# Merged hi/lo passes in the per-batch low-rank projection, wider stationary slices in the LoRA-B products, and one ScalarE reordering for batch 1

A Trainium2 kernel in raw Bass, reviewed for correctness before it was run.

## The reference

~~~python
import numpy as np
import jax
import jax.numpy as jnp
def _softmax(x, axis=-1):
    return jax.nn.softmax(x, axis=axis)
def _gelu(x):
    return jax.nn.gelu(x, approximate=True)
def _silu(x):
    return jax.nn.silu(x)
def _sigmoid(x):
    return jax.nn.sigmoid(x)
def _layernorm(x, axis=-1, eps=1e-05):
    m = jnp.mean(x, axis=axis, keepdims=True)
    v = jnp.var(x, axis=axis, keepdims=True)
    return (x - m) / jnp.sqrt(v + eps)
def _scatter_add(tgt, idx, src, axis=0):
    return tgt.at[idx].add(src)
def _segment_sum(src, seg, n):
    return jax.ops.segment_sum(src, seg, n)
kernel_name = 'mk_cond_resid_d2_seqx_r4_ffe75e'
def setup_inputs(seed: int=0):
    np.random.seed(seed)
    _w = jnp.asarray
    def _rec_inputs():
        import jax
        import jax.numpy as jnp
        _rk = jax.random.key(seed)
        x = -0.000125 + 0.9999 * jax.random.normal(jax.random.fold_in(_rk, 1), (8, 256, 1024), jnp.float32)
        _lenS = 256 - jax.random.randint(jax.random.fold_in(_rk, 7), (8,), 0, max(1, 256 // 4) + 1, jnp.int32)
        _lenS2 = 256 - jax.random.randint(jax.random.fold_in(_rk, 8), (8,), 0, max(1, 256 // 4) + 1, jnp.int32)
        itok_B_0_2 = jax.random.randint(jax.random.fold_in(_rk, 11), (8,), 0, 3, jnp.int32)
        itok_B_0_23 = jax.random.randint(jax.random.fold_in(_rk, 12), (8,), 0, 24, jnp.int32)
        return (x, itok_B_0_2, itok_B_0_23)
    x, itok_B_0_2, itok_B_0_23 = _rec_inputs()
    def _L0_cond_setup():
        import jax, jax.numpy as jnp
        import numpy as np
        B, S, D_IN, D_OUT = (4, 512, 1024, 1024)
        R, NUM_LABELERS = (32, 5)
        LORA_SCALING = 16 / 32
        key = jax.random.key(seed)
        k1, k2, k3, k4, k5 = jax.random.split(key, 5)
        x = jax.random.normal(k1, (B, S, D_IN), dtype=jnp.float32)
        labeler_index = jax.random.randint(k2, (B,), 0, NUM_LABELERS, dtype=jnp.int64)
        W = jax.random.normal(k3, (D_OUT, D_IN), dtype=jnp.float32) * 0.02
        lora_A = jax.random.normal(k4, (NUM_LABELERS, D_IN, R), dtype=jnp.float32) * 0.02
        lora_B_w = jax.random.normal(k5, (D_OUT, R), dtype=jnp.float32) * 0.02
        return {'x': x, 'labeler_index': labeler_index, 'W': W, 'lora_A': lora_A, 'lora_B_w': lora_B_w}
    _L0_cond_all = _L0_cond_setup()
    _L0_cond_in = {k: v for k, v in _L0_cond_all.items() if k in ('W', 'lora_A', 'lora_B_w')}
    del _L0_cond_all
    def _L1_cond_setup():
        import jax, jax.numpy as jnp
        import numpy as np
        R = 16
        ALPHA = 32
        SCALING = ALPHA / R
        SLOTS = 32
        IN_F = 1024
        OUT_F = 1024
        B, T = (8, 256)
        key = jax.random.key(seed)
        k1, k2, k3, k4, k5, k6 = jax.random.split(key, 6)
        x = jax.random.normal(k1, (B, T, IN_F), dtype=jnp.float32)
        adapter_mapping = jax.random.randint(k2, (B,), 0, SLOTS, dtype=jnp.int32)
        W = jax.random.normal(k3, (OUT_F, IN_F), dtype=jnp.float32) * 0.02
        b = jax.random.normal(k4, (OUT_F,), dtype=jnp.float32) * 0.02
        lora_As = jax.random.normal(k5, (SLOTS, IN_F, R), dtype=jnp.float32) * 0.02
        lora_Bs = jax.random.normal(k6, (SLOTS, R, OUT_F), dtype=jnp.float32) * 0.02
        return {'x': x, 'adapter_mapping': adapter_mapping, 'W': W, 'b': b, 'lora_As': lora_As, 'lora_Bs': lora_Bs}
    _L1_cond_all = _L1_cond_setup()
    _L1_cond_in = {k: v for k, v in _L1_cond_all.items() if k in ('W', 'b', 'lora_As', 'lora_Bs')}
    del _L1_cond_all
    return {'x': x, 'itok_B_0_2': itok_B_0_2, 'itok_B_0_23': itok_B_0_23, 'L0_cond_W': _L0_cond_in['W'], 'L0_cond_lora_A': _L0_cond_in['lora_A'], 'L0_cond_lora_B_w': _L0_cond_in['lora_B_w'], 'L1_cond_W': _L1_cond_in['W'], 'L1_cond_b': _L1_cond_in['b'], 'L1_cond_lora_As': _L1_cond_in['lora_As'], 'L1_cond_lora_Bs': _L1_cond_in['lora_Bs']}
def reference(x, itok_B_0_2, itok_B_0_23, L0_cond_W, L0_cond_lora_A, L0_cond_lora_B_w, L1_cond_W, L1_cond_b, L1_cond_lora_As, L1_cond_lora_Bs):
    import jax
    import jax.numpy as jnp
    def _L0_cond_ref(x, labeler_index, W, lora_A, lora_B_w):
        import jax, jax.numpy as jnp
        import numpy as np
        B, S, D_IN, D_OUT = (4, 512, 1024, 1024)
        R, NUM_LABELERS = (32, 5)
        LORA_SCALING = 16 / 32
        base = jnp.einsum('bsi,oi->bso', x, W)
        labelers_A = lora_A[labeler_index]
        low = jnp.einsum('bsi,bir->bsr', x, labelers_A)
        delta = jnp.einsum('bsr,or->bso', low, lora_B_w) * LORA_SCALING
        return base + delta
    def _L1_cond_ref(x, adapter_mapping, W, b, lora_As, lora_Bs):
        import jax, jax.numpy as jnp
        import numpy as np
        R = 16
        ALPHA = 32
        SCALING = ALPHA / R
        SLOTS = 32
        IN_F = 1024
        OUT_F = 1024
        B, T = (8, 256)
        base_out = jnp.einsum('bti,oi->bto', x, W) + b
        A = lora_As[adapter_mapping]
        Bm = lora_Bs[adapter_mapping]
        lora_h = jnp.einsum('bti,bir->btr', x, A)
        lora_out = jnp.einsum('btr,bro->bto', lora_h, Bm)
        return base_out + lora_out * SCALING
    x = x + _L0_cond_ref(x, itok_B_0_2, L0_cond_W, L0_cond_lora_A, L0_cond_lora_B_w)
    x = x + _L1_cond_ref(x, itok_B_0_23, L1_cond_W, L1_cond_b, L1_cond_lora_As, L1_cond_lora_Bs)
    return x
_drawn_inputs = setup_inputs
def setup_inputs(seed=0):
    import zlib
    import numpy as np
    out = dict(_drawn_inputs(seed))
    spreads = {}
    factors = {'L1_cond_b': 5.047}
    for name, (base, spread) in spreads.items():
        noise = np.random.default_rng([zlib.crc32(name.encode()), seed]).standard_normal(out[name].shape)
        drawn = base * np.exp(spread * noise) if base else spread * noise
        out[name] = jnp.asarray(drawn.astype(out[name].dtype))
    for name, factor in factors.items():
        out[name] = (out[name] * factor).astype(out[name].dtype)
    return out
~~~

## The kernel before

This version passed the check below.

Parts that the change does not touch are left out, as marked.

~~~python
from contextlib import ExitStack
import concourse.bass as bass
from concourse import mybir
ACT = mybir.ActivationFunctionType
ALU = mybir.AluOpType
BF16 = mybir.dt.bfloat16
F32 = mybir.dt.float32
F32R = mybir.dt.float32r
B, T, D, RA, RB, NL, NS = 8, 256, 1024, 32, 16, 5, 32
S0, S1 = 0.5, 2.0
K = D // 128
H = K // 2
U = RA + RB
NWARM = 7
class Order:
    def __init__(self, names):
        self.names = list(names)
        self.at = {n: i + 1 for i, n in enumerate(self.names)}
        assert len(self.at) == len(self.names)
PIECES = [(0, 256), (256, 512)]
def loads():
    out = []
# ... lines 23 to 30 left out
def lora_kernel(nc, xT, w0, w1T, la, lb, las, lbs, bias, i0, i1, out):
# ... lines 32 to 51 left out
    act_prog += h([("B21", 0, 1)]) + [("HP", 1)]
    dve_prog += [("HP", 0)] + l_([("B21", 0, 1)]) + [("LP", 0), ("LP", 1)]
    for k in range(1, H):
        act_prog += h([("B21", k, k + 1), ("A12", k, k + 1)])
        if k == H - 1:
            dve_prog += [("I", "B11", 0), ("I", "A11", 0)]
        dve_prog += l_([("B21", k, k + 1), ("A12", k, k + 1)])
    for k in range(H):
        act_prog += h([("B11", k, k + 1), ("A11", k, k + 1)])
        if k + 1 < H:
            dve_prog += [("I", "B11", k + 1), ("I", "A11", k + 1)]
        dve_prog += l_([("B11", k, k + 1), ("A11", k, k + 1)])
    act_prog += [("WH",), ("MZ", 0), ("MZ", 1), ("MZ", 2), ("MZ", 3), ("A1H",), ("WN",)]
    dve_prog += [("WL",)]
    for k in range(H):
# ... lines 67 to 69 left out
        if k == 0:
            dve_prog += [("A1L",)]
        dve_prog += [("S4", k), ("T4", k)] + l_([("S2", k, k + 1), ("T2", k, k + 1)])
        if k == 1:
            dve_prog += [("M11", i) for i in range(H)]
            act_prog += [("GTS", 0), ("T0",), ("BC",), ("BT", 0)]
    for k in range(H):
        act_prog += h([("T1", k, k + 1), ("S1", k, k + 1)])
        dve_prog += l_([("T1", k, k + 1), ("S1", k, k + 1)])
    dve_prog += [("T3", k) for k in range(H)] + [("A1D",), ("WS",)]
    for k in range(H):
        act_prog += h([("S3", k, k + 1)]) + ([("T1",)] if k == 0 else []) + h([("T3", k, k + 1)])
        dve_prog += l_([("S3", k, k + 1), ("T3", k, k + 1)])
        if k in (0, 1):
            act_prog += [("U2s", 2 * k), ("U2s", 2 * k + 1)]
    act_prog += h(two("A22")) + [("A1DH",), ("WSH",), ("P5s", 0), ("P5s", 1)] + h([("B22", 0, 2)])
    act_prog += [("P5s", 2), ("P5s", 3)] + h([("B22", 2, 4)])
    dve_prog += l_(two("A22")) + [("A1DL",), ("WSL",)] + l_(two("B22"))
    dve_prog += [("BR", 0), ("TT",), ("TU",), ("TM",)]
    act_prog += h(two("M11")) + [("TMH",), ("B1H",)] + h(two("S4") + two("T4")) + [("BQ", 0, q) for q in (1, 2, 3)]
    dve_prog += l_(two("M11")) + [("TML",), ("B1L",)] + [("M22", i) for i in range(H)] + l_(two("S4") + two("T4"))
    act_prog += h([("M22", 0, 2)]) + [("BT", 1)] + h([("M22", 2, 4)]) + [("GTS", 1)] + [("BQ", 1, q) for q in (1, 2, 3)]
    dve_prog += l_([("M22", 0, 2)]) + [("BR", 1)] + l_([("M22", 2, 4)]) + [("RG", g, c) for c in range(2) for g in range(2)]
    act_prog += [("xH", 0, 0)] + [("GR", j) for j in range(2)] + [("BH",), ("xH", 0, 1), ("aH", 0), ("gH", 0), ("RH", 0)]
    act_prog += [("RC", 0, g) for g in range(4)]
    dve_prog += [("xL", 0, 0), ("M12", 0), ("xL", 0, 1), ("SA", 0, 1), ("aL", 0), ("SA", 0, 3), ("gL", 0), ("BL",)]
    for i in range(H):
        dve_prog += ([("M12", i)] if i > 0 else []) + ([("SA", 0, 2)] if i == 0 else [("SA", 0, 4)] if i == 1 else l_([("V1", i - 2, i - 1)]))
        dve_prog += [("V1", i), ("V3", i)] + ([("RL", 0)] if i == 1 else [])
        act_prog += h([("V1", i, i + 1)])
        act_prog += h([("M21", 0, 1)] if i == 1 else [("M21", 1, 2), ("M21", 2, 3)] if i == 2 else [])
    act_prog += [("SH", 0, 1)] + h([("V3", 0, 2)]) + [("SH", 0, 2)] + h(two("V2")) + h([("V3", 2, 4)])
    dve_prog += l_([("V1", 2, 3)]) + [("SL", 0, 1)] + l_([("V1", 3, 4), ("V3", 0, 2)]) + [("SL", 0, 2)] + l_(two("V2"))
    act_prog += [("SH", 0, 3), ("SH", 0, 4), ("E1", 0)] + h([("M21", 3, 4)]) + [("UH", 0), ("E2", 0)]
    dve_prog += l_([("V3", 2, 4)]) + [("SL", 0, 3), ("SL", 0, 4)] + l_(one("M21")) + [("V4", i) for i in range(H)]
    dve_prog += [("UT", 0), ("U2", 0), ("UL", 0)] + l_([("V4", 0, 2)])
    act_prog += h(two("V4")) + [("xH", 1, 0), ("E3", 0), ("aH", 1), ("gH", 1), ("xH", 1, 1)]
    dve_prog += [("C22a", 0)] + [("UC", 0, g) for g in range(4)] + l_([("V4", 2, 4)]) + [("xL", 1, 0), ("xL", 1, 1)]
    dve_prog += [("aL", 1), ("gL", 1), ("C11", 0), ("C22b", 0), ("C12", 0)]
    act_prog += [("SH", 1, n) for n in range(1, 5)] + [("E4", 0), ("UH", 1), ("E1", 1), ("RH", 1)]
    dve_prog += [("SL", 1, n) for n in range(1, 5)] + [("UT", 1), ("U2", 1), ("UL", 1), ("RL", 1)]
    dve_prog += [("UC", 1, g) for g in range(4)]
    for b in range(1, B):
        more = b + 1 < B
        act_prog += [("E1", b)] if b > 1 else []
        act_prog += [("RC", b, g) for g in range(4)]
        if more:
            act_prog += [("aH", b + 1), ("gH", b + 1), ("xH", b + 1, 0), ("E2", b), ("xH", b + 1, 1)]
            dve_prog += [("aL", b + 1), ("gL", b + 1), ("xL", b + 1, 0), ("xL", b + 1, 1)]
        else:
            act_prog.append(("E2", b))
        act_prog.append(("E3", b))
        dve_prog.append(("C22a", b))
        if more:
            act_prog += [("UH", b + 1)] + [("SH", b + 1, n) for n in range(1, 5)]
            dve_prog += [("UT", b + 1), ("U2", b + 1), ("UL", b + 1)]
        dve_prog += [("C11", b), ("C22b", b)]
        if more:
            dve_prog += [("SL", b + 1, n) for n in range(1, 4)]
        act_prog.append(("E4", b))
        dve_prog.append(("C12", b))
        if more:
            act_prog.append(("RH", b + 1))
            dve_prog += [("SL", b + 1, 4), ("RL", b + 1)] + [("UC", b + 1, g) for g in range(4)]
    act_at, dve_at = Order(act_prog).at, Order(dve_prog).at
    H_at = {(n[1], k): v for n, v in act_at.items() if n[0] == "H" for k in range(n[2], n[3])}
    L_at = {(n[1], k): v for n, v in dve_at.items() if n[0] == "L" for k in range(n[2], n[3])}
    H_at["A12", 0], L_at["A12", 0] = act_at["HP", 1], dve_at["LP", 1]
    XBANK, ZBANK, YBANK, DBANK, UBANK = (5, 1), 6, 7, 0, 4
    ctx = ExitStack()
    with ctx:
        sem = lambda n: ctx.enter_context(nc.semaphore(n))
        base = -(-nc.sbuf_base // 64) * 64
        arena = ctx.enter_context(nc.sbuf_tensor("arena", [128, (nc.sbuf_usable_end - base) // 4 - 16], F32))
        def at(name, shape, dt, offset):
            return nc.alloc_sbuf_tensor_at(name, [128] + shape, dt, offset=base + offset)
        oR = {q: 8192 * n for n, q in enumerate(("A11", "B12", "A21", "A22", "B11", "B22", "A12", "B21"))}
        raw = {q: at("r" + q, [H, 512], F32, o) for q, o in oR.items()}
        oS = {s: 65536 + 16384 * n for n, s in enumerate("abcdef")}
        slots = {s: at("s" + s, [2, H, 512], F32R, o) for s, o in oS.items()}
        low = {s: at("low" + s, [H, 512], F32, oS[s] + 8192) for s in "ef"}
        oQ = 65536 + 6 * 16384
        assert base + oQ + 48952 <= nc.sbuf_usable_end - 64
        MM11 = at("MM11", [2, H, 512], F32R, oR["A11"])
        MM21 = at("MM21", [2, H, 512], F32R, oR["A12"])
        SH = at("SH", [4, 2, H, 128], F32R, oS["e"])
        zo = [at(f"zo{n}", [512], F32, oR["A21"] + 2048 * i) for i, n in enumerate(("11", "12", "22", "21"))]
        Rg = at("Rg", [2, D], F32, oR["B11"])
        G = at("G", [K, B * RB], F32, oR["B22"])
        R = at("R", [D], F32R, oR["B22"] + 4096)
        ones = at("ones", [T], F32, oR["B22"] + 4096)
        M11 = at("M11", [H, 512], F32, oQ)
        warm = at("warm", [512], BF16, oQ)
        scrap = at("scrap", [16], F32, oQ + 1024)
        A1 = at("A1", [2, K, B * RB], F32R, oQ + 8192)
        A1d = at("A1d", [2, H, B * RB], F32R, oQ + 16384)
        B1 = at("B1", [2, D], F32R, oQ + 20480)
        gts = at("gts", [D], F32, oQ + 28672)
        rawB1 = at("rawB1", [D], F32, oR["B11"])
        W = at("W", [K, 96], F32R, oQ + 32768)
        Ws = at("Ws", [H, 96], F32R, oQ + 35840)
        Wn = at("Wn", [H, 96], F32R, oQ + 37376)
        rawA1 = at("rawA1", [B, K, RB], F32, oQ + 38912)
        Brep = at("Brep", [D], F32, oQ + 38912)
        Tm = at("Tm", [B, RA], F32, oQ + 43008)
        THL = at("THL", [2, B, RA], F32R, oQ + 44032)
        rawB0 = at("rawB0", [K, RA], F32, oQ + 44032)
        Bh = at("Bh", [512], F32, oQ + 20480)
        t0 = at("t0", [256], F32, oQ + 43008)
        t1 = at("t1", [2, 128], F32, oQ + 30720)
        Tt = at("Tt", [RA], F32, oQ + 48704)
        Bt = at("Bt", [512], F32, oQ + 46080)
        ident = at("ident", [128], F32, oQ + 48128)
        mask = at("mask", [B], F32, oQ + 48640)
        mk = at("mk", [1], F32, oQ + 48832)
        braw = at("braw", [D], F32, oR["B21"])
        bhl = at("bhl", [2, D], F32R, oR["A12"])
        xraw = at("xraw", [K, T], F32, oQ + 8192)
        X1 = at("X1", [2, H, T], F32R, oQ + 16384)
        X2 = [at("X20", [2, H, T], F32R, oQ + 24576), at("X21", [2, H, T], F32R, oQ)]
        slot = at("slot", [K, 128], F32R, oQ + 32768)
        STA = [at(f"STA{i}", [T], F32R, oQ + 36864 + 1536 * i) for i in range(2)]
        STC = [at(f"STC{i}", [128], F32R, oQ + 37888 + 1536 * i) for i in range(2)]
        RC = at("RC", [512], F32R, oQ + 39936)
        Rraw = at("Rraw", [D], F32, oQ + 42496)
        rawA0 = at("rawA0", [K, RA], F32, oQ + 46592)
        tmp = at("tmp", [T], F32, oQ + 47616)
        HOME = {"A12": "b", "B21": "d", "A11": "a", "B11": "c", "S2": "e", "T2": "f", "S3": "a", "T3": "f", "S1": "c",
                "A22": "d", "B22": "e", "T1": "b", "S4": "a", "T4": "b", "M22": "c", "V1": "f", "V2": "b", "V3": "a",
                "V4": "d"}
        FROM = {"S3": "A11", "T3": "B12", "S1": "A21", "T1": "B11", "S4": "A12", "T4": "B21", "M22": "A22", "V3": "A21",
                "V4": "A22"}
        def home(q):
            return {"M11": MM11, "M21": MM21}[q] if q in ("M11", "M21") else slots[HOME[q]]
        def source(q, lo, hi):
            if q in ("S2", "V1"):
                return low["e" if q == "S2" else "f"][:, lo:hi, :]
            if q == "T2":
                return low["f"][:, lo:hi, :]
            if q in ("M11", "V2"):
                return M11[:, lo:hi, :]
            if q == "M21":
                return bank[lo][:, :].unsqueeze(1)
            return raw[FROM.get(q, q)][:, lo:hi, :]
        bank = [ctx.enter_context(nc.psum_tensor(f"bank{i}", [128, 512], F32)) for i in range(8)]
        s_pe, s_act, s_dve = sem("s_pe"), sem("s_act"), sem("s_dve")
# ... lines 216 to 223 left out
        pool_prog = ["id0", "ident", "mk0", "mk1", "mask", "wz", "mka", "mkb", "mkc", "tz"]
        pool_prog += ["slot", "RC", "ones", "v0"]
        pool_prog += [("SA", b, n) for b in range(1, B) for n in (1, 3, 2, 4)]
        pool_at = Order([n for n in pool_prog if n != "v0"]).at
# ... lines 228 to 231 left out
        def _(eng):
# ... lines 233 to 243 left out
            eng.memset(Ws[:, :, 0:RA].bitcast(F32), 0.0)
            eng.memset(W[:, :, 0:RA].bitcast(F32), 0.0).then_inc(s_pool, 1)
            eng.memset(mk[:, :], -1.0).then_inc(s_pool, 1)
            eng.wait_ge(s_pool, pool_at["mka"])
# ... lines 248 to 255 left out
            for b in range(B):
                eng.dma_start(rawA1[:, b, :, :], las[bass.ds(ia1[b], 1), :, :, :].rearrange(
                    "o p k r -> p (o k) r")).then_inc(d_A1, 16)
            def add(name, k, o, i):
                eng.dma_start(o, i, accum_op=ALU.add).then_inc(d_sum[name, k], 16)
            for k in range(H):
                if k > 1:
# ... lines 263 to 272 left out
            def load_v(b):
                if b >= 1:
                    eng.wait_ge(s_dve, dve_at["RL", b - 1])
                    eng.wait_ge(s_act, act_at["RC", b - 1, 3])
                for o in (96, 112):
# ... lines 278 to 284 left out
            for op in pool_prog[10:]:
# ... lines 286 to 317 left out
                ins.then_inc(s_pool, 1)
        def xhl(b, half, p, k, c):
            return (X1 if half == 0 else X2[b % 2])[:, p, k, c]
        def s_raw(n):
# ... lines 322 to 324 left out
        def _(eng):
# ... lines 326 to 345 left out
            def load_x(b):
                if b >= 1:
                    eng.wait_ge(s_dve, dve_at["SL", b - 1, 4])
                else:
                    eng.wait_ge(s_pe, pe_at["GTa",])
                eng.dma_start(xraw[:, :, :], xT[b]).then_inc(d_x, 16)
            def load_r(b):
                g, q = divmod(b, 4)
                if b >= 1:
                    eng.wait_ge(s_dve, dve_at["RL", b - 1])
                else:
                    eng.wait_ge(s_dve, dve_at["RG", 1, 1])
# ... lines 358 to 398 left out
        def _(eng):
# ... lines 400 to 419 left out
            def wait_home(q, lo, hi):
# ... lines 421 to 423 left out
                if q in last:
                    eng.wait_ge(s_pe, pe_at[last[q]])
                elif q == "M11":
                    eng.wait_ge(s_dve, max(L_at["S3", k] for k in range(lo, hi)))
# ... lines 428 to 430 left out
            for op in act_prog:
# ... lines 432 to 529 left out
                elif k == "xH":
# ... lines 531 to 536 left out
                    elif b == 1:
                        eng.wait_ge(s_dve, dve_at["V4", H - 1])
                    else:
                        eng.wait_ge(s_pe, pe_at["P4", b - 2])
                    ins = copy(xhl(b, h, 0, slice(0, H), slice(0, T)), xraw[:, H * h:H * (h + 1), :])
                elif k == "aH":
                    b = op[1]
                    eng.wait_ge(d_a0, 16 * (b + 1))
                    if b == 0:
                        eng.wait_ge(s_pool, pool_at["slot"])
                    else:
                        eng.wait_ge(s_pe, pe_at["U", b - 1])
# ... lines 549 to 581 left out
        def _(eng):
            def rest(o, i, h):
                return eng.tensor_tensor(o, i, h.bitcast(F32), ALU.subtract)
            for op in dve_prog:
# ... lines 586 to 705 left out
                elif k == "TM":
                    eng.wait_ge(s_dve, dve_at["TU",])
                    eng.wait_ge(s_pool, pool_at["mask"])
                    ins = eng.tensor_tensor(Tm[:, :, :], Tt[:, :].unsqueeze(1).to_broadcast([128, B, RA]),
                                            mask[:, :].unsqueeze(2).to_broadcast([128, B, RA]), ALU.mult)
                elif k == "TML":
                    eng.wait_ge(s_act, act_at["TMH",])
                    ins = rest(THL[:, 1, :, :], Tm[:, :, :], THL[:, 0, :, :])
                elif k == "BR":
                    c = op[1]
                    eng.wait_ge(s_act, act_at["BT", c])
                    if c == 0:
                        eng.wait_ge(s_dve, dve_at["A1DL",])
                        eng.tensor_tensor(Brep[0:32, 0:512], Bh[0:32, :], Bt[0:32, :], ALU.add).then_inc(s_dve, 1)
                        continue
                    ins = eng.scalar_tensor_tensor(out=Brep[0:32, 512 * c:512 * (c + 1)], in0=bank[5][0:32, :],
                                                   scalar=S0, in1=Bt[0:32, :], op0=ALU.mult, op1=ALU.add)
                elif k == "RG":
                    _, g, c = op
                    eng.wait_ge(s_pe, pe_at["TB", g, c])
                    eng.wait_ge(s_act, act_at["BQ", c, 3])
                    ins = eng.tensor_tensor(Rg[:, g, 512 * c:512 * (c + 1)], bank[4 + 2 * g + c][:, :],
                                            Brep[:, 512 * c:512 * (c + 1)], ALU.add)
                elif k == "RL":
                    eng.wait_ge(s_act, act_at["RH", op[1]])
                    eng.wait_ge(s_pool, pool_at["mkc"])
                    ins = eng.scalar_tensor_tensor(out=R[64:128, :], in0=R[64:128, :].bitcast(F32), scalar=mk[64:128, 0:1],
                                                   in1=Rraw[64:128, :], op0=ALU.mult, op1=ALU.add)
                elif k == "BL":
                    eng.wait_ge(s_act, act_at["BH",])
                    ins = rest(bhl[0:1, 1, :], braw[0:1, :], bhl[0:1, 0, :])
                elif k == "xL":
                    _, b, h = op
                    eng.wait_ge(s_act, act_at["xH", b, h])
                    a = slice(0, H), slice(0, T)
                    ins = rest(xhl(b, h, 1, *a), xraw[:, H * h:H * (h + 1), :], xhl(b, h, 0, *a))
                elif k == "SA":
                    n = op[2]
                    xa1, xa2, xb1, xb2 = x_quarters()
                    eng.wait_ge(s_dve, dve_at[{1: ("xL", 0, 1), 3: ("SA", 0, 1), 2: ("SA", 0, 3), 4: ("SA", 0, 2)}[n]])
                    o, i0_, i1_, f = {1: (xb2, xb1, xb2, ALU.add), 3: (xb1, xa1, xb1, ALU.subtract),
                                      2: (xa1, xb2, xa1, ALU.subtract), 4: (xa2, xa2, xa1, ALU.subtract)}[n]
                    ins = eng.tensor_tensor(o, i0_, i1_, f)
                elif k == "SL":
                    _, b, n = op
                    eng.wait_ge(s_act, act_at["SH", b, n])
                    ins = rest(SH[:, n - 1, 1, :, :], s_raw(n), SH[:, n - 1, 0, :, :])
                elif k == "aL":
                    eng.wait_ge(s_act, act_at["aH", op[1]])
                    ins = rest(slot[:, :, RA:2 * RA], rawA0[:, :, :], slot[:, :, 0:RA])
                elif k == "gL":
                    b = op[1]
                    eng.wait_ge(s_act, act_at["gH", b])
                    ins = rest(slot[:, :, 64:64 + RB], G[:, :, RB * b:RB * (b + 1)], slot[:, :, 96:96 + RB])
                elif k == "UT":
                    eng.wait_ge(s_act, act_at["UH", op[1]])
                    ins = rest(tmp[:, :], bank[UBANK][:, 0:T], STA[op[1] % 2][:, :])
                elif k == "U2":
                    b = op[1]
                    eng.wait_ge(s_dve, dve_at["UT", b])
                    ins = eng.tensor_copy(STA[b % 2][64:96, :], bank[UBANK][0:RA, 0:T])
                elif k == "UL":
                    b = op[1]
                    eng.wait_ge(s_dve, dve_at["UT", b])
                    ins = eng.tensor_tensor(STA[b % 2][32:64, :], bank[UBANK][32:64, 0:T], tmp[0:RA, :], ALU.add)
                elif k == "UC":
                    _, b, g = op
                    eng.wait_ge(s_dve, dve_at["UT", b])
                    if b < 2:
                        eng.wait_ge(d_one, 128)
                    t = slice(128 * (g // 2), 128 * (g // 2 + 1))
                    ins = eng.tensor_tensor(STC[b % 2][32 * g:32 * g + RB, :], bank[UBANK][64:64 + RB, t],
                                            tmp[96:96 + RB, t], ALU.add)
                elif k in ("C11", "C22a", "C22b", "C12"):
                    b = op[1]
                    z, bk, n = {"C11": (0, ZBANK, "R"), "C22a": (2, YBANK, "P5"), "C22b": (2, DBANK, "R"),
                                "C12": (1, YBANK, "P3" if b else "R")}[k]
                    eng.wait_ge(s_pe, pe_at[n, b])
                    if k == "C22b":
                        eng.wait_ge(s_dve, dve_at["C22a", b])
                    else:
                        eng.wait_ge(s_act, act_at[("E1", "E2", "E3")[z], b])
                    ins = eng.tensor_tensor(zo[z][:, :], bank[bk][:, :], zo[z][:, :], ALU.add)
                ins.then_inc(s_dve, 1)
        @block.tensor
        def _(eng):
            mm = eng.matmul
            signals = []
            def done(ins, *name):
                signals.append(name)
                ins.then_inc(s_pe, 1)
            eng.wait_ge(s_dve, dve_at["WM",])
            for _ in range(NWARM):
                mm(bank[3][:, :], warm[:, 0:128], warm[:, :], start=True, stop=True)
            cols = lambda i: slice(128 * i, 128 * (i + 1))
            PASSES = ((0, 0), (0, 1), (1, 0))
            def by_rows(name, first, a, b, banks, start):
                sa, sb = home(a), home(b)
                for k in range(H):
                    pieces = (a, k) == ("A12", 0)
                    eng.wait_ge(s_act, H_at[b, k])
                    if not pieces:
                        eng.wait_ge(s_act, H_at[a, k])
                    for i in range(H):
                        bk = bank[banks + i]
                        if k == 0 and first is not None:
                            eng.wait_ge(*first[i])
                        if pieces and i == 0:
                            eng.wait_ge(s_dve, dve_at["HP", 0])
                        elif pieces and i == 2:
                            eng.wait_ge(s_act, act_at["HP", 1])
                        mm(bk[:, :], sa[:, 0, k, cols(i)], sb[:, 0, k, :], start=(start and k == 0), stop=False,
                           skip_group_check=True)
                        if i == 0:
                            eng.wait_ge(s_dve, L_at[b, k])
                        mm(bk[:, :], sa[:, 0, k, cols(i)], sb[:, 1, k, :], start=False, stop=False, skip_group_check=True)
                        if pieces and i % 2 == 0:
                            eng.wait_ge(s_dve, dve_at["LP", i // 2])
                        elif i == 0:
                            eng.wait_ge(s_dve, L_at[a, k])
                        ins = mm(bk[:, :], sa[:, 1, k, cols(i)], sb[:, 0, k, :], start=False, stop=(k == H - 1),
                                 skip_group_check=True)
                        if k == H - 1:
                            done(ins, name, i)
            def by_columns(name, first, a, b, banks, start):
                sa, sb = home(a), home(b)
                for i in range(H):
                    first(i)
                    for n, (x, y) in enumerate(PASSES):
                        for k in range(H):
                            if i == 0 and n == 0:
                                eng.wait_ge(s_act, max(H_at[a, k], H_at[b, k]))
                            elif i == 0 and n == 1:
                                eng.wait_ge(s_dve, L_at[b, k])
                            elif i == 0:
                                eng.wait_ge(s_dve, L_at[a, k])
                            ins = mm(bank[banks + i][:, :], sa[:, x, k, cols(i)], sb[:, y, k, :],
                                     start=(start and n == 0 and k == 0), stop=(n == 2 and k == H - 1),
                                     skip_group_check=True)
                    done(ins, name, i)
            by_rows("m2", None, "A12", "B21", H, True)
            by_rows("m1", None, "A11", "B11", 0, True)
            eng.wait_ge(s_act, act_at["A1H",])
            eng.wait_ge(s_dve, dve_at["A1L",])
            eng.wait_ge(s_act, act_at["MZ", 0])
            for n, (x, y) in enumerate(PASSES):
                for m in range(K):
                    q = slots["a"] if m < H else slots["b"]
                    ins = mm(bank[4][:, :], A1[:, x, m, :], q[:, y, m % H, :],
                             start=(n == 0 and m == 0), stop=(n == 2 and m == K - 1))
            done(ins, "GT", 0)
            eng.wait_ge(s_act, act_at["MZ", 2])
            eng.wait_ge(s_dve, dve_at["WL",])
            for m in range(K):
                ins = mm(bank[6][0:2 * RA, 0:256], W[:, m, RA:3 * RA], A1[:, :, m, :], start=(m == 0), stop=(m == K - 1))
            done(ins, "T")
            eng.wait_ge(s_act, act_at["MZ", 1])
            for m in range(K):
                q = slots["c"] if m < H else slots["d"]
                mm(bank[5][0:64, :], W[:, m, RA:3 * RA], q[:, 0, m % H, :], start=(m == 0), stop=False)
                ins = mm(bank[5][0:64, :], W[:, m, 0:2 * RA], q[:, 1, m % H, :], start=False, stop=(m == K - 1))
            done(ins, "BP", 0)
            by_rows("m6", [(s_dve, dve_at["M11", i]) for i in range(H)], "S2", "T2", 0, False)
            eng.wait_ge(s_act, act_at["T0",])
            for y in range(2):
                ins = eng.transpose(bank[6][:, 128 * y:128 * (y + 1)], t0[:, 128 * y:128 * (y + 1)], ident[:, :])
            done(ins, "TT")
            by_rows("m5", [(s_act, act_at[n]) for n in (("GTS", 0), ("BT", 0), ("T1",), ("MZ", 3))], "S1", "T1", H, True)
            by_rows("m7", [(s_act, act_at["U2s", i]) for i in range(H)], "S3", "T3", 0, False)
            def second_gt(halves):
                for m0 in halves:
                    for n, (x, y) in enumerate(PASSES):
                        for m in range(m0, m0 + H):
                            w, q = (A1[:, x, m, :], slots["c"]) if m < H else (A1d[:, x, m - H, :], slots["d"])
                            ins = mm(bank[7][:, :], w, q[:, y, m % H, :], start=(n == 0 and m == 0),
                                     stop=(n == 2 and m == K - 1), skip_group_check=True)
                return ins
            eng.wait_ge(s_act, act_at["P5s", 3])
            eng.wait_ge(s_dve, L_at["S1", H - 1])
            done(second_gt([0]), "GTa")
            eng.wait_ge(s_dve, max(dve_at["WSL",], L_at["B22", H - 1]))
            eng.wait_ge(s_act, act_at["P5s", 1])
            eng.wait_ge(s_act, act_at["WN",])
            for m in range(K):
                w, q = (Ws, slots["e"]) if m < H else (Wn, slots["f"])
                mm(bank[5][0:64, :], w[:, m % H, RA:3 * RA], q[:, 0, m % H, :], start=(m == 0), stop=False)
                ins = mm(bank[5][0:64, :], w[:, m % H, 0:2 * RA], q[:, 1, m % H, :], start=False, stop=(m == K - 1))
            done(ins, "BP", 1)
            eng.wait_ge(s_act, act_at["A1DH",])
            eng.wait_ge(s_dve, max(dve_at["A1DL",], L_at["A22", H - 1]))
            done(second_gt([H]), "GT", 1)
            eng.wait_ge(s_dve, max(dve_at["TML",], dve_at["B1L",]))
            for c in range(2):
                if c == 0:
                    eng.wait_ge(s_act, max(act_at["P5s", 0], act_at["P5s", 2]))
                else:
                    eng.wait_ge(s_dve, dve_at["BR", 1])
                    eng.wait_ge(s_act, act_at["GTS", 1])
                for n, (x, y) in enumerate(((0, 1), (1, 0), (0, 0))):
                    for g in range(2):
                        r = slice(64 * g, 64 * (g + 1))
                        ins = mm(bank[4 + 2 * g + c][:, :], THL[r, x, 4 * g:4 * g + 4, :].rearrange("p b r -> p (b r)"),
                                 B1[r, y, 512 * c:512 * (c + 1)], start=(n == 0), stop=(n == 2))
                        if n == 2:
                            done(ins, "TB", g, c)
# ... lines 911 to 916 left out
                        ins = eng.transpose(bank[6 + j][:, 128 * n:128 * (n + 1)], gts[:, 128 * i:128 * (i + 1)], ident[:, :])
                    done(ins, "TR", j)
            def third(i):
                if i == 1:
                    transposes()
                eng.wait_ge(s_dve, dve_at["RG", *divmod(i, 2)])
                if i >= 2:
                    eng.wait_ge(s_act, act_at["GR", i - 2])
            by_columns("m3", third, "S4", "B22", H, True)
            by_columns("m4", lambda i: eng.wait_ge(s_dve, dve_at["M22", i]), "A22", "T4", 0, False)
            TA, TB_ = slice(0, 128), slice(128, 256)
            def low_rank(b):
                eng.wait_ge(s_dve, dve_at["xL", b, 1])
                eng.wait_ge(s_dve, dve_at["gL", b])
                if b == 0:
                    eng.wait_ge(s_dve, dve_at["M12", UBANK - H])
                else:
                    eng.wait_ge(s_dve, dve_at["UC", b - 1, 3])
                for p in range(2):
                    for k in range(K):
                        ins = mm(bank[UBANK][:, 0:T], slot[:, k, :], xhl(b, k // H, p, k % H, slice(0, T)),
                                 start=(p == 0 and k == 0), stop=(p == 1 and k == K - 1))
                done(ins, "U", b)
            def product(bk, x, m, start, lead=None, stop=True, passes=range(3)):
                for n in passes:
                    px, pm = ((1, 0), (0, 1), (0, 0))[n]
                    for k in range(H):
                        if lead is not None:
                            lead(n, k)
                        ins = mm(bk[:, :], x(px, k), m(pm, k), start=(start and n == 0 and k == 0),
                                 stop=(stop and n == 2 and k == H - 1), skip_group_check=True)
                return ins
            def delta(bk, b, tok, j, start=False):
                c = slice(512 * j, 512 * (j + 1))
                return mm(bk[:, :], STA[b % 2][:, tok], R[:, c], start=start, stop=True, skip_group_check=True)
            low_rank(0)
            for b in range(B):
                bX, bZ, bY, bD = bank[XBANK[b % 2]], bank[ZBANK], bank[YBANK], bank[DBANK]
                xa1, xb1 = (lambda p, k, t=t: xhl(b, 0, p, k, t) for t in (TA, TB_))
                xa2, xb2 = (lambda p, k, t=t: xhl(b, 1, p, k, t) for t in (TA, TB_))
                s = {n: (lambda p, k, n=n: SH[:, n - 1, p, k, :]) for n in range(1, 5)}
                m_ = lambda q: (lambda p, k: home(q)[:, p, k, :])
                def made(q):
                    if b > 0:
                        return None
                    def lead(p, k):
                        if p == 0:
                            eng.wait_ge(s_act, H_at[q, k])
                        elif p == 1:
                            eng.wait_ge(s_dve, L_at[q, k])
                    return lead
                for step in batch_steps(b):
                    if step == "P1":
# ... lines 970 to 973 left out
                        else:
                            eng.wait_ge(s_dve, dve_at["V4", XBANK[1]])
                        ins = product(bX, xa1, m_("M11"), True, made("M11"))
                    elif step == "P2a":
                        eng.wait_ge(s_dve, dve_at[("C11", b - 1) if b >= 1 else ("M12", ZBANK - H)])
                        product(bZ, xa2, m_("M21"), True, made("M21"), stop=False, passes=(0,))
                        continue
                    elif step == "P2":
                        if b >= 1:
                            eng.wait_ge(s_dve, dve_at["C11", b - 1])
                        product(bZ, xa2, m_("M21"), True, made("M21"), stop=False, passes=range("P2a" in batch_steps(b), 3))
                        eng.wait_ge(s_dve, dve_at["UL", b])
                        eng.wait_ge(s_dve, dve_at["RL", b])
                        ins = delta(bZ, b, TA, 0)
                    elif step == "P6":
                        eng.wait_ge(s_act, act_at["E1", b])
                        eng.wait_ge(s_dve, dve_at["SL", b, 2])
                        ins = product(bX, s[2], m_("V2"), False, made("V2"))
                    elif step == "P5":
                        if b >= 1:
                            eng.wait_ge(s_dve, dve_at["C12", b - 1])
                        else:
                            eng.wait_ge(s_dve, dve_at["M12", YBANK - H])
                        eng.wait_ge(s_dve, dve_at["SL", b, 1])
                        ins = product(bY, s[1], m_("V1"), True, made("V1"))
                    elif step == "P7":
                        eng.wait_ge(s_act, act_at["E2", b])
                        eng.wait_ge(s_dve, dve_at["SL", b, 3])
                        ins = product(bX, s[3], m_("V3"), False, made("V3"))
                    elif step == "D":
                        if b >= 1:
                            eng.wait_ge(s_dve, dve_at["C22b", b - 1])
                        else:
                            eng.wait_ge(s_dve, dve_at["V4", DBANK])
                        ins = delta(bD, b, TB_, 1, start=True)
                    elif step == "U":
# ... lines 1010 to 1019 left out
                    elif step == "P3":
                        eng.wait_ge(s_dve, dve_at["C22a", b])
                        eng.wait_ge(s_dve, dve_at["SL", b, 4])
                        product(bY, s[4], m_("M22"), False, made("M22"), stop=False)
                        ins = delta(bY, b, TA, 1)
# ... lines 1025 to 1030 left out
_INS = ["xT", "w0", "w1T", "la", "lb", "las", "lbs", "bias", "i0", "i1"]
def kernel(**inputs):
# ... lines 1033 to 1050 left out
    args = [nc.dram_tensor(n, arrays[n].shape, mybir.dt.from_np(arrays[n].dtype), kind="ExternalInput").ap()
            for n in _INS]
    out = nc.dram_tensor("out", (B * T, D), F32, kind="ExternalOutput").ap()
# ... lines 1054 to 1057 left out
~~~

## The change

The low-rank projection of each batch streams the high and low halves of x side by side as one 512-column moving operand. This takes eight matmuls instead of sixteen, and a new VectorE step `UX` folds the low-half columns back into the residual. The LoRA-B products read their weights through one flat view over `W`, `Ws` and `Wn` and use 96 stationary columns instead of 64, with 64 only on the last pair. For batch 1, ScalarE evacuates `E2` before it splits the first half of the next x.

~~~diff
--- before.py
+++ after.py
@@ -101,29 +101,31 @@
     act_prog += [("SH", 0, 1)] + h([("V3", 0, 2)]) + [("SH", 0, 2)] + h(two("V2")) + h([("V3", 2, 4)])
     dve_prog += l_([("V1", 2, 3)]) + [("SL", 0, 1)] + l_([("V1", 3, 4), ("V3", 0, 2)]) + [("SL", 0, 2)] + l_(two("V2"))
     act_prog += [("SH", 0, 3), ("SH", 0, 4), ("E1", 0)] + h([("M21", 3, 4)]) + [("UH", 0), ("E2", 0)]
     dve_prog += l_([("V3", 2, 4)]) + [("SL", 0, 3), ("SL", 0, 4)] + l_(one("M21")) + [("V4", i) for i in range(H)]
-    dve_prog += [("UT", 0), ("U2", 0), ("UL", 0)] + l_([("V4", 0, 2)])
+    dve_prog += [("UT", 0), ("UX", 0), ("U2", 0), ("UL", 0)] + l_([("V4", 0, 2)])
     act_prog += h(two("V4")) + [("xH", 1, 0), ("E3", 0), ("aH", 1), ("gH", 1), ("xH", 1, 1)]
     dve_prog += [("C22a", 0)] + [("UC", 0, g) for g in range(4)] + l_([("V4", 2, 4)]) + [("xL", 1, 0), ("xL", 1, 1)]
     dve_prog += [("aL", 1), ("gL", 1), ("C11", 0), ("C22b", 0), ("C12", 0)]
     act_prog += [("SH", 1, n) for n in range(1, 5)] + [("E4", 0), ("UH", 1), ("E1", 1), ("RH", 1)]
-    dve_prog += [("SL", 1, n) for n in range(1, 5)] + [("UT", 1), ("U2", 1), ("UL", 1), ("RL", 1)]
+    dve_prog += [("SL", 1, n) for n in range(1, 5)] + [("UT", 1), ("UX", 1), ("U2", 1), ("UL", 1), ("RL", 1)]
     dve_prog += [("UC", 1, g) for g in range(4)]
     for b in range(1, B):
         more = b + 1 < B
         act_prog += [("E1", b)] if b > 1 else []
         act_prog += [("RC", b, g) for g in range(4)]
         if more:
-            act_prog += [("aH", b + 1), ("gH", b + 1), ("xH", b + 1, 0), ("E2", b), ("xH", b + 1, 1)]
+            act_prog += [("aH", b + 1), ("gH", b + 1)]
+            act_prog += [("E2", b), ("xH", b + 1, 0)] if b == 1 else [("xH", b + 1, 0), ("E2", b)]
+            act_prog.append(("xH", b + 1, 1))
             dve_prog += [("aL", b + 1), ("gL", b + 1), ("xL", b + 1, 0), ("xL", b + 1, 1)]
         else:
             act_prog.append(("E2", b))
         act_prog.append(("E3", b))
         dve_prog.append(("C22a", b))
         if more:
             act_prog += [("UH", b + 1)] + [("SH", b + 1, n) for n in range(1, 5)]
-            dve_prog += [("UT", b + 1), ("U2", b + 1), ("UL", b + 1)]
+            dve_prog += [("UT", b + 1), ("UX", b + 1), ("U2", b + 1), ("UL", b + 1)]
         dve_prog += [("C11", b), ("C22b", b)]
         if more:
             dve_prog += [("SL", b + 1, n) for n in range(1, 4)]
         act_prog.append(("E4", b))
@@ -168,8 +170,9 @@
         rawB1 = at("rawB1", [D], F32, oR["B11"])
         W = at("W", [K, 96], F32R, oQ + 32768)
         Ws = at("Ws", [H, 96], F32R, oQ + 35840)
         Wn = at("Wn", [H, 96], F32R, oQ + 37376)
+        Wall = at("Wall", [2 * K, 96], F32R, oQ + 32768)
         rawA1 = at("rawA1", [B, K, RB], F32, oQ + 38912)
         Brep = at("Brep", [D], F32, oQ + 38912)
         Tm = at("Tm", [B, RA], F32, oQ + 43008)
         THL = at("THL", [2, B, RA], F32R, oQ + 44032)
@@ -759,19 +762,22 @@
                     ins = rest(slot[:, :, 64:64 + RB], G[:, :, RB * b:RB * (b + 1)], slot[:, :, 96:96 + RB])
                 elif k == "UT":
                     eng.wait_ge(s_act, act_at["UH", op[1]])
                     ins = rest(tmp[:, :], bank[UBANK][:, 0:T], STA[op[1] % 2][:, :])
+                elif k == "UX":
+                    eng.wait_ge(s_dve, dve_at["UT", op[1]])
+                    ins = eng.tensor_tensor(tmp[:, :], bank[UBANK][:, T:2 * T], tmp[:, :], ALU.add)
                 elif k == "U2":
                     b = op[1]
                     eng.wait_ge(s_dve, dve_at["UT", b])
                     ins = eng.tensor_copy(STA[b % 2][64:96, :], bank[UBANK][0:RA, 0:T])
                 elif k == "UL":
                     b = op[1]
-                    eng.wait_ge(s_dve, dve_at["UT", b])
+                    eng.wait_ge(s_dve, dve_at["UX", b])
                     ins = eng.tensor_tensor(STA[b % 2][32:64, :], bank[UBANK][32:64, 0:T], tmp[0:RA, :], ALU.add)
                 elif k == "UC":
                     _, b, g = op
-                    eng.wait_ge(s_dve, dve_at["UT", b])
+                    eng.wait_ge(s_dve, dve_at["UX", b])
                     if b < 2:
                         eng.wait_ge(d_one, 128)
                     t = slice(128 * (g // 2), 128 * (g // 2 + 1))
                     ins = eng.tensor_tensor(STC[b % 2][32 * g:32 * g + RB, :], bank[UBANK][64:64 + RB, t],
@@ -796,8 +802,16 @@
                 ins.then_inc(s_pe, 1)
             eng.wait_ge(s_dve, dve_at["WM",])
             for _ in range(NWARM):
                 mm(bank[3][:, :], warm[:, 0:128], warm[:, :], start=True, stop=True)
+            wflat = Wall[:, :, :].rearrange("p k r -> p (k r)")
+            def up_pass(m, half, q, last):
+                for y in range(2):
+                    lo = 96 * (8 * half + m) + RA * (1 - y)
+                    n = 2 * RA if last else 3 * RA
+                    ins = mm(bank[5][0:n, :], wflat[:, lo:lo + n], q[:, y, m % H, :], start=(m == 0 and y == 0),
+                             stop=(m == K - 1 and y == 1), skip_group_check=True)
+                return ins
             cols = lambda i: slice(128 * i, 128 * (i + 1))
             PASSES = ((0, 0), (0, 1), (1, 0))
             def by_rows(name, first, a, b, banks, start):
                 sa, sb = home(a), home(b)
@@ -860,11 +874,9 @@
                 ins = mm(bank[6][0:2 * RA, 0:256], W[:, m, RA:3 * RA], A1[:, :, m, :], start=(m == 0), stop=(m == K - 1))
             done(ins, "T")
             eng.wait_ge(s_act, act_at["MZ", 1])
             for m in range(K):
-                q = slots["c"] if m < H else slots["d"]
-                mm(bank[5][0:64, :], W[:, m, RA:3 * RA], q[:, 0, m % H, :], start=(m == 0), stop=False)
-                ins = mm(bank[5][0:64, :], W[:, m, 0:2 * RA], q[:, 1, m % H, :], start=False, stop=(m == K - 1))
+                ins = up_pass(m, 0, slots["c"] if m < H else slots["d"], False)
             done(ins, "BP", 0)
             by_rows("m6", [(s_dve, dve_at["M11", i]) for i in range(H)], "S2", "T2", 0, False)
             eng.wait_ge(s_act, act_at["T0",])
             for y in range(2):
@@ -886,11 +898,9 @@
             eng.wait_ge(s_dve, max(dve_at["WSL",], L_at["B22", H - 1]))
             eng.wait_ge(s_act, act_at["P5s", 1])
             eng.wait_ge(s_act, act_at["WN",])
             for m in range(K):
-                w, q = (Ws, slots["e"]) if m < H else (Wn, slots["f"])
-                mm(bank[5][0:64, :], w[:, m % H, RA:3 * RA], q[:, 0, m % H, :], start=(m == 0), stop=False)
-                ins = mm(bank[5][0:64, :], w[:, m % H, 0:2 * RA], q[:, 1, m % H, :], start=False, stop=(m == K - 1))
+                ins = up_pass(m, 1, slots["e"] if m < H else slots["f"], m == K - 1)
             done(ins, "BP", 1)
             eng.wait_ge(s_act, act_at["A1DH",])
             eng.wait_ge(s_dve, max(dve_at["A1DL",], L_at["A22", H - 1]))
             done(second_gt([H]), "GT", 1)
@@ -931,12 +941,11 @@
                 if b == 0:
                     eng.wait_ge(s_dve, dve_at["M12", UBANK - H])
                 else:
                     eng.wait_ge(s_dve, dve_at["UC", b - 1, 3])
-                for p in range(2):
-                    for k in range(K):
-                        ins = mm(bank[UBANK][:, 0:T], slot[:, k, :], xhl(b, k // H, p, k % H, slice(0, T)),
-                                 start=(p == 0 and k == 0), stop=(p == 1 and k == K - 1))
+                for k in range(K):
+                    x = (X1 if k < H else X2[b % 2])[:, :, k % H, :]
+                    ins = mm(bank[UBANK][:, :], slot[:, k, :], x, start=(k == 0), stop=(k == K - 1))
                 done(ins, "U", b)
             def product(bk, x, m, start, lead=None, stop=True, passes=range(3)):
                 for n in passes:
                     px, pm = ((1, 0), (0, 1), (0, 0))[n]
~~~

## The check

The check is the build for the chip, then a run in the instruction-level simulator with its race detector on. The run must end, and the outputs must be finite and agree with the reference within bounds. The ways it can end:

A. it passes
B. a data race: two accesses to the same memory (SBUF, PSUM or DRAM) that nothing orders, a PSUM bank conflict among them
C. a semaphore race: a wait that different increments can meet, or an increment or clear that is not ordered with a wait and can change what the wait sees
D. deadlock or hang: instructions wait on each other for ever, whether the build finds the cycle, the simulator stops, or the run times out
E. NaN or inf turns up in an output or on the way
F. wrong values: finite, but they differ from the reference by more than the check allows
G. a read of memory that was never written or still holds another tile's data, or an access out of bounds
H. the build refuses the kernel: no space, an operand or instruction that the hardware rules do not allow, or a check of the builder such as low-precision accumulation
I. the chip stops the program with an error

## The review, before the run

**U bank and the split sum (most rewritten).**
- `low_rank` fills all 512 columns of bank 4. Columns 0:256 hold slot·x_hi and columns 256:512 hold slot·x_lo.
- The operand `X1[:, :, k % H, :]` is [128, 2, 256], which gives 512 fp32, exactly one bank. The `T` product already passes a 3-D `A1[:, :, m, :]` against a 2-D output, so the form is accepted.
- `start=(k == 0)` covers the whole output, so no column inherits old data.
- Algebra: `UT` leaves A_hi·x_hi − hi in `tmp`, and `UX` adds A_hi·x_lo. `UL` then adds A_lo·x_hi from rows 32:64. `UC` does the same with rows 64:80 and `tmp` rows 96:112.
- Only lo·lo terms are lost, along with the x_lo part of the operand that meets R_lo. Both are second order.

**Ordering on `tmp` and bank 4.**
- `UX` waits on `UT`; `UL` and `UC` now wait on `UX`. `U2` reads only PSUM and still waits on `UT` before overwriting `STA` rows.
- The next `U` waits on `dve_at["UC", b - 1, 3]`, which follows `UX`. The next `UT` waits on `UH`, which needs that `U`. So neither `tmp` nor columns 256:512 are overwritten early.
- For b = 0, the wait on `("M12", 0)` guards bank 4. The old 256-column version already needed that bank free.
- `("UX", b)` appears once for each b: 0 and 1 in the prologue, 2..7 from the loop. `Order`'s uniqueness assert holds and thresholds are looked up by name. The branch falls through to `ins.then_inc(s_dve, 1)`.

**Flat weight view.**
- `Wall` is 16·96·4 = 6144 bytes from oQ+32768. `W` ends at 35840, `Ws` at 37376 and `Wn` at 38912, so the three tile it exactly.
- For m = 7 in half 0, the slice is 704:800, which reaches 32 columns into `Ws` row 0. Pool zeroes those just before the `W` memset that carries the `wz` increment. The old code already needed that increment ordered before `BP 0`.
- A later rewrite of `Ws` cannot meet this read. `BP 0` reads slot c, which `S1` reuses, and `WS` follows the `S1` lows in the VectorE program. The wait in `wait_home` is not shown, but reuse of slot c already required it.
- For m = 3 in half 1, the slice reaches `Wn` row 0; `act_at["WN",]` is waited on before the loop.
- For m = 7 in half 1, n = 64 gives 1472:1536 and 1440:1504, both in bounds.

**Bank 5, rows 64:96.**
- These are new writes that no shown reader uses. Rows 0:64 receive the same products in the same order.
- `MZ 1` and `P5s 1` drain the bank before each group, so the extra quadrant meets no other engine.
- In half 1 the last pair covers only 64 rows, so quadrant 2 never sees `stop`. `skip_group_check=True` is set on these matmuls. The PSUM page of the Trainium skill says `last_mm` has no observable effect, and the later `TB` group starts with `start=True` over all 128 rows.
- Mixed tile sizes in one bank should be harmless, because the matmuls stay in program order.

**ScalarE order at b = 1.**
- `E2` already preceded `xH(2,1)`. On VectorE, `xL(2,0)` is followed directly by `xL(2,1)`, so nothing needed by `E2` could sit between them.
- `P6(1)` waits on `E1(1)` and `SL(1,2)`, both earlier in their programs. No new cycle appears.
- `xL` waits on its own `xH` by name, so nothing relied on the old position.

**Buffer reuse.** `slot`, `STA` and `STC` overlay `Ws` and `Wn`. The last readers of those are still `BP 1`, so existing guards stand.

**Least trusted:** the unclosed quadrant of bank 5 followed by `TB`, which does not skip the group check. Trouble needs the checker to record skipped starts per quadrant. Next is the hidden wait set around `E2` and `xH`.

A 0.83, B 0.04, C 0.01, D 0.03, E 0.01, F 0.03, G 0.02, H 0.02, I 0.01

Forecast: A.

## The result

The version read memory that it had not written, or went out of bounds.

~~~text
RuntimeError: Attempt to read data for sbuf tensor Wall_87 (id: 45) accessed memory that's potentially conflicting with
  - W_84 (line 147, 
~~~

## The repair

A later version passed the same check. Against the failing version:

~~~diff
--- before.py
+++ after.py
@@ -162,22 +162,20 @@
         ones = at("ones", [T], F32, oR["B22"] + 4096)
         M11 = at("M11", [H, 512], F32, oQ)
         warm = at("warm", [512], BF16, oQ)
         scrap = at("scrap", [16], F32, oQ + 1024)
         A1 = at("A1", [2, K, B * RB], F32R, oQ + 8192)
         A1d = at("A1d", [2, H, B * RB], F32R, oQ + 16384)
         B1 = at("B1", [2, D], F32R, oQ + 20480)
         gts = at("gts", [D], F32, oQ + 28672)
         rawB1 = at("rawB1", [D], F32, oR["B11"])
-        W = at("W", [K, 96], F32R, oQ + 32768)
-        Ws = at("Ws", [H, 96], F32R, oQ + 35840)
-        Wn = at("Wn", [H, 96], F32R, oQ + 37376)
         Wall = at("Wall", [2 * K, 96], F32R, oQ + 32768)
+        W, Ws, Wn = Wall[:, 0:K, :], Wall[:, K:K + H, :], Wall[:, K + H:2 * K, :]
         rawA1 = at("rawA1", [B, K, RB], F32, oQ + 38912)
         Brep = at("Brep", [D], F32, oQ + 38912)
         Tm = at("Tm", [B, RA], F32, oQ + 43008)
         THL = at("THL", [2, B, RA], F32R, oQ + 44032)
         rawB0 = at("rawB0", [K, RA], F32, oQ + 44032)
         Bh = at("Bh", [512], F32, oQ + 20480)
         t0 = at("t0", [256], F32, oQ + 43008)
         t1 = at("t1", [2, 128], F32, oQ + 30720)
         Tt = at("Tt", [RA], F32, oQ + 48704)
~~~

## Why

**The fault.** The change gives the bytes written through `W`, `Ws` and `Wn` one more allocation, and reads them through it:

`W = at("W", [K, 96], F32R, oQ + 32768)`
`Wall = at("Wall", [2 * K, 96], F32R, oQ + 32768)`

With K = 8 and H = 4, `Wall` is 16 · 96 · 4 = 6144 bytes. `W` is its first 3072 bytes, `Ws` (oQ + 35840) the next 1536 and `Wn` (oQ + 37376) the last 1536. The addresses agree exactly.

In the code printed, `Wall` occurs in only two places: its allocation and `wflat = Wall[:, :, :].rearrange("p k r -> p (k r)")`, which `up_pass` reads. The writes shown go through the other names, for example `eng.memset(W[:, :, 0:RA].bitcast(F32), 0.0)` and `eng.memset(Ws[:, :, 0:RA].bitcast(F32), 0.0)`.

Here the simulator refuses a matmul's read of bytes that still belong to another tensor. When a matmul reads through `Wall`, the bytes are held under `W`. The tool says just this: a read for `Wall_87` touches memory "potentially conflicting with" `W_84`.

**Which read.** Every read of `Wall` is in `up_pass`, on TensorE, and the first call is in the `BP 0` loop with m = 0, y = 0. There `lo = 96 * (8 * 0 + 0) + 32 * (1 - 0) = 32` and `n = 96`, so it reads elements 32:128, all inside `W` (0:768). That agrees with `W_84` heading the list. The `T` product just before it reads `W` under its own name. The message does not name the instruction, so this placement is inferred from program order.

Counting lines back from the diff headers puts line 147 of the failing version on `return nc.alloc_sbuf_tensor_at(...)`, the body of `at`. The number therefore points to where `W_84` was allocated, not to a bad write.

**The repair.** It allocates only `Wall` and makes the other three views of it:

`W, Ws, Wn = Wall[:, 0:K, :], Wall[:, K:K + H, :], Wall[:, K + H:2 * K, :]`

Writers and readers now share one tensor, so the bytes read under `Wall` were written under `Wall`. What matters is that the writes to `W`, `Ws` and `Wn` now go through slices of `Wall`. Overlap by itself is not the fault: `slot` is also allocated at oQ + 32768 in the version that passed.

The views start at the old offsets: K · 96 · 4 = 3072 and (K + H) · 96 · 4 = 4608. No address, wait or semaphore changes. The repair corrects which tensor the bytes are declared to belong to. It moves no data and adds no ordering.

**What has nothing to do with it.** The repair leaves `UX`, the 512-column `low_rank`, the 96-column `up_pass` with its 64-column last pair, and the `E2`/`xH` order at b = 1 as they were, and that version passed. Those parts therefore build, run without a reported race and give accepted values.

**Not settled.** The message is cut off after its first entry, so whether `Ws`, `Wn` or `arena` followed is not shown. Keeping separate allocations and reading each weight slice through its own name would also suit the rule. It would fail to cover the 96-column slices that run past a tensor's end, such as 704:800 at m = 7 of half 0 (not run).

## On a chip

Probably no harm: the failing and repaired versions address the same bytes under the same waits, and the SBUF page of the Trainium skill describes an engine operand as a start address with steps and counts, with no room for a tensor's identity. Only the checker is shown to object. This rests on the code's offsets and that page, and no run on a chip is shown.

## The review in hindsight

The review had the right object in hand and asked only half the question. It wrote that "`Wall` is 16·96·4 = 6144 bytes from oQ+32768" and that "the three tile it exactly", then went on to bounds and semaphore order. It took for granted that equal addresses make a read legal, and did not check under which tensor the bytes had been written.

The printed code would have shown this. `Wall` has no writer anywhere in it, only `wflat` as a reader, while the visible memsets name `W` and `Ws`. A tensor with its own `at` call that a plain matmul reads but that is never written, over bytes written through other names, runs straight into the simulator's refusal of such a matmul's read of bytes that belong to another tensor.

The least-trusted place, the open quadrant of bank 5 before `TB`, proved harmless in this check, since the repaired version keeps it and passes. The findings on `UX`, bank 4, the slice bounds and the `E2` order were not contradicted: that code passed unchanged. G was given 0.02.

## What to carry to other kernels

When a change adds a second allocation over bytes that already have a name, list the writers and readers of each name separately. Here a separately allocated name that was read but never written, over bytes written through another name, was refused by the simulator although its address arithmetic was exact. To read neighbouring tensors as one flat range, allocate the range once and make the parts slices of it. Checking offsets and semaphores does not cover this, because the check follows the tensor and not only the address.
